# A change to a kernel

A Trainium2 kernel in raw Bass. Each change is traced through the code before it is run; then its result is given, and at the end why.

## The inputs

The reference program's inputs, by name, type and shape:

~~~text
x: float32 [16, 512, 128]
adj: float32 [512, 512]
L0_gnn_alpha_train: float32 [512]
L0_gnn_w: float32 [128, 128]
L0_gnn_d: float32 [128]
L0_gnn_fc_in_w: float32 [128, 128]
L0_gnn_fc_in_b: float32 [128]
L1_gnn_W_lin: float32 [128, 128]
L1_gnn_W_val: float32 [128, 128]
L1_gnn_a: float32 [4, 32]
L1_gnn_W_out: float32 [128, 128]
L1_gnn_src: int32 [256]
L1_gnn_dst: int32 [256]
~~~

## The kernel

This version passes the check below. Parts that the changes do not touch are left out, as marked.

~~~python
from contextlib import ExitStack
from math import comb
import concourse.bass as bass
from concourse import mybir
ALU = mybir.AluOpType
ACT = mybir.ActivationFunctionType
AX_X = mybir.AxisListType.X
F32 = mybir.dt.float32
F32R = mybir.dt.float32r
BF16 = mybir.dt.bfloat16
I32 = mybir.dt.int32
U32 = mybir.dt.uint32
P = 128
STEPS = 8
DT = 1.0 / STEPS
POW = 3
# ... lines 17 to 21 left out
def gnn_two_layers(nc, x, adj, alpha, w, d, fc_w, fc_b, W_lin, W_val, a, W_out, src, dst, out):
    B, N, D = x.shape
    E = src.shape[0]
    HEADS, DH = a.shape
    NT = N // P
    ET = E // P
    GB = 4
    NG = B // GB
    W = GB * D
    GH = GB * HEADS
    BLOCKS = (STEPS + POW) // POW
    assert D == P and N == NT * P and E == 2 * P and NT == 4 and BLOCKS == 3 and W == 512
    with ExitStack() as ctx:
        def sb(name, shape, dt=F32, where=ctx):
            return where.enter_context(nc.sbuf_tensor(name, shape, dt))
# ... lines 37 to 39 left out
        MT = [sb(f"MT{j}_{k}", [P, NT, N], F32R) for j in (1, 2, 3) for k in ("hi", "lo")]
        M1h, M1l, M2h, M2l, M3h, M3l = MT
        Zh = sb("Zh", [P, POW, BLOCKS * D], F32R)
        Zl = sb("Zl", [P, POW, BLOCKS * D], F32R)
        TB = sb("TB", [P, NT, D])
# ... lines 45 to 48 left out
        ident = sb("ident", [P, P])
# ... lines 50 to 64 left out
        Vh = sb("Vh", [P, 2, POW, N], F32R)
        Vl = sb("Vl", [P, 2, POW, N], F32R)
# ... lines 67 to 71 left out
        with ExitStack() as before:
            lr = sb("lr", [P, 2 * E], F32, before)
# ... lines 74 to 76 left out
        with ExitStack() as early:
            A = sb("A", [P, NT, N], F32, early)
            Mf = sb("Mf", [P, NT, NT, P], F32, early)
            Mh = sb("Mh", [P, NT, NT, P], F32R, early)
            Ml = sb("Ml", [P, NT, NT, P], F32R, early)
            stack = sb("stack", [P, STEPS + 1, 2 * D + 1], F32, early)
            wraw = sb("wraw", [P, 4, D], F32, early)
            feat = sb("feat", [P, 4, D], F32, early)
# ... lines 85 to 97 stand in the diff
            keyrow = sb("keyrow", [P, E], F32, middle_scope)
            nrow = sb("nrow", [P, 2, E], F32, middle_scope)
        B2h = sb("B2h", [P, NT, W], F32R)
        B2l = sb("B2l", [P, NT, W], F32R)
        B1 = sb("B1", [P, NT, W])
        Ch = sb("Ch", [P, NT, W], F32R)
        Cl = sb("Cl", [P, NT, W], F32R)
        Gh = sb("Gh", [P, 2, 2 * E], F32R)
# ... lines 106 to 112 stand in the diff
        small = lr[:, 3 * P:3 * P + 32]
        tiny = lr[:, 3 * P + 32:3 * P + 64]
        norm2 = sb("norm2", [P, 2, GB * NT])
        carrier = sb("carrier", [P, 1])
        colf = tiny[:, 0:2 * ET].rearrange("p (t s) -> p t s", s=2)
        keycol, rank = tiny[:, 4:4 + ET], tiny[:, 6:6 + ET]
        ncol = tiny[:, 8:8 + 2 * ET].rearrange("p (t s) -> p t s", s=2)
        hm = tiny[:, 16:16 + 2 * HEADS]
        logb = lr[:, 3 * P + 64:3 * P + 64 + ET * GH].rearrange("p (t b) -> p t b", t=ET)
        icol = lr[:, 3 * P + 96:3 * P + 96 + 2 * ET].bitcast(I32).rearrange("p (s t) -> p s t", t=ET)
        flat = lr[:, 3 * P + 104:3 * P + 104 + ET].bitcast(U32)
# ... lines 124 to 131 stand in the diff
        names = """ld_alpha ld_w ld_stack ld_cols ld_idx ld_l1 ld_a vv_free iota_done
            sig_done m_step m_done m_hi m_lo_first m_lo_rest mt_mm mt_hi mt_lo z_step r_mm r_sb st_mm st_sb
            zt_done zt_mm zk_hi zk_lo ln1_step ln1_var ln1_std ln1_done w_mm3 w_hi w_lo id_done
            tb_step tb_mm u_sb bb_sb tb_hi tb_lo tb_out tb_added
            ed_step ed_mm ed_sb ed_flat ed_pick ed_picked ed_log ed_done lg_mm
# ... lines 137 to 140 left out
        S = type("Semaphores", (), {n: sem(n) for n in names})
# ... lines 142 to 156 left out
        def ht(t):
            return (lrt if t % 2 else lr)[:, :]
        HW = W // 2
# ... lines 160 to 196 left out
        def part(t):
            return slice(t * P, (t + 1) * P)
        block = ctx.enter_context(nc.Block())
        @block.sync
        def _(sp):
# ... lines 202 to 207 left out
            sp.dma_start(small[:, 5:6], a.rearrange("h (e o) -> (h e) o", o=1)).then_inc(S.ld_a, 16)
# ... lines 209 to 224 left out
        def _(pool):
# ... lines 226 to 230 left out
            pool.iota(small[:, 8:8 + ET], [[1, ET]], base=0, channel_multiplier=ET, **exact).then_inc(S.iota_done, 1)
            pool.iota(small[:, 12:12 + HEADS], [[-DH, HEADS]], base=0, channel_multiplier=1, **exact).then_inc(S.iota_done, 1)
# ... lines 233 to 243 left out
            def add_bias(g):
                for t in range(NT):
                    if t == 0:
                        pool.wait_ge(S.z_lo, g * (GB * NT) + GB * NT)
                    pool.tensor_tensor(xg(g, None, t), xg(g, None, t), TB[:, t:t + 1, :].to_broadcast([P, GB, D]),
                                       ALU.add).then_inc(S.tb_added, 1)
            def x0_norm(g, b):
# ... lines 251 to 256 left out
                pool.tensor_tensor(xo, xo, rstd1[:, bass.ds(n, NT), None].to_broadcast([P, NT, D]), ALU.mult).then_inc(S.x0_t, 1)
# ... lines 258 to 267 left out
            pool.wait_ge(S.tb_out, 1)
# ... lines 269 to 273 left out
        def _(pe):
            def product(o, ah, al, bh, bl, start, stop):
                pe.matmul(o, ah, bh, start=start, stop=False)
                pe.matmul(o, ah, bl, start=False, stop=False)
                return pe.matmul(o, al, bh, start=False, stop=stop)
            def setup_features():
                pe.wait_ge(S.id_done, 1)
                pe.wait_ge(S.ld_w, 16)
                pe.transpose(PZ[0][:, 0:P], wraw[:, 0, :], ident[:, :]).then_inc(S.r_mm, 1)
# ... lines 283 to 285 left out
            def setup_power(i):
# ... lines 287 to 291 left out
                pe.matmul(PZ[1][:, 0:2 * D + 1], R, stack[:, i - 1, :], start=True, stop=True).then_inc(S.st_mm, 1)
            def setup_transposes(t0, t1):
                for t in range(t0, t1):
                    pe.wait_ge(S.m_done, t + 1)
                    for c in range(NT):
                        mm = pe.transpose((PV + PA)[c][:, part(t)], Mf[:, t, c, :], ident[:, :])
                        if t == NT - 1:
                            mm.then_inc(S.mt_mm, 1)
            def setup_square(j, c0, c1):
                inh, inl = (M1h, M1l) if j == 2 else (M2h, M2l)
                for c in range(c0, c1):
                    if j == 3 and c == 3:
                        pe.wait_ge(S.v_lo, 2 * POW)
                    for t in range(NT):
                        if j == 2 and t % 2 == 0:
                            setup_power(2 * c + t // 2 + 1)
                        if c == 0:
                            if j == 2:
                                pe.wait_ge(S.m_lo_rest if t // 2 else S.m_lo_first, t % 2 + 1)
                            pe.wait_ge(S.mt_lo, NT * (j - 2) + t + 1)
                        mm = product((PL + PA)[c][:, :], Mh[:, t, c, :], Ml[:, t, c, :], inh[:, t, :], inl[:, t, :],
                                     t == 0, t == NT - 1)
                    mm.then_inc(S.mt_mm, 1)
            def setup_z():
                for i in range(BLOCKS):
                    if i == 0:
                        pe.wait_ge(S.zt_done, 1)
                        pe.wait_ge(S.w_lo, 1)
                    for j in range(POW):
                        mm = pe.transpose((PZ + PV)[i][:, part(j)], ztk(POW * i + j), ident[:, :])
                    mm.then_inc(S.zt_mm, 1)
            def setup_weights():
                pe.wait_ge(S.ld_l1, 48)
# ... lines 325 to 360 stand in the diff
                pe.wait_ge(S.tb_out, 1)
                for s in range(2):
                    for t in range(ET):
                        mm = pe.matmul(PL[0][:, s * E:(s + 1) * E], ecolb[:, s, t, :], perm[:, t, :], start=(t == 0), stop=(t == ET - 1))
                for r in range(ET):
                    for t in range(ET):
                        mm = pe.matmul(PL[1][:, 2 * r:2 * r + 2], perm[:, t, part(r)], colf[:, t, :], start=(t == 0), stop=(t == ET - 1))
                mm.then_inc(S.ed_mm, 1)
            def setup_logs():
                pe.wait_ge(S.ed_log, 2)
                for t in range(ET):
                    mm = pe.matmul(PL[0][0:GH, part(t)], logb[:, t, :], ident[:, :], start=True, stop=True)
                mm.then_inc(S.lg_mm, 1)
            def powers(g, b, j0=0, j1=POW):
                n = g * GB + b
                if j0 == 0:
                    pe.wait_ge(S.x0_lo, n + 1)
                xs = b % 2
                for j in range(j0, j1):
                    i = g * (GB * POW) + (b * POW + j)
                    o = VB[j]
                    if not (type(g) is int and g == 0 and b == 0):
                        pe.wait_ge(S.v_lo, i - 2)
                        if b == 0 and j == 2:
                            pe.wait_ge(S.a2_out, g * NT)
                    elif j == 2:
                        pe.wait_ge(S.mt_lo, 2 * NT)
                    for t in range(NT):
                        if j == 0:
                            pe.matmul(o[:, part(t)], x0h[:, xs, t, :], identr[:, :], start=True, stop=False)
                            mm = pe.matmul(o[:, part(t)], x0l[:, xs, t, :], identr[:, :], start=False, stop=True)
                        else:
                            mh, ml = (M1h, M1l) if j == 1 else (M2h, M2l)
                            mm = product(o[:, :], x0h[:, xs, t, :], x0l[:, xs, t, :], mh[:, t, :], ml[:, t, :],
                                         t == 0, t == NT - 1)
                    mm.then_inc(S.v_mm, 1)
            def blocks(g, b):
                for t in range(NT):
                    i = g * (GB * NT) + (b * NT + t)
                    if type(g) is int and g == 0 and b == 0 and t < 2:
                        pe.wait_ge(S.zk_lo, BLOCKS)
                    else:
                        pe.wait_ge(S.z_lo, i - 1)
                    o = PZ[t % 2][:, 0:BLOCKS * D]
                    for j in range(POW):
                        if t == 0:
                            pe.wait_ge(S.v_lo, g * (GB * POW) + (b * POW + j + 1))
                        mm = product(o, Vh[:, b % 2, j, part(t)], Vl[:, b % 2, j, part(t)], Zh[:, j, :], Zl[:, j, :],
                                     j == 0, j == POW - 1)
                    mm.then_inc(S.z_mm, 1)
# ... lines 411 to 431 left out
            def gather(g, b, last=False):
                if last:
                    pe.wait_ge(E_.x1, NT + b + 1)
                if b == 2 and not last:
                    pe.wait_ge(S.u_lr, g * 2 + 1)
                elif b == 3 and not last:
                    pe.wait_ge(S.q_cp, g * 2 + 1)
                o = gather_bank(b, last)
                for t in range(NT):
                    if last and b % 2 == 0:
                        pe.wait_ge(E_.h_lo, NT * (b // 2) + t + 1)
                    elif b == 0:
                        pe.wait_ge(S.h_lo, g * NT + (t + 1))
                    pe.matmul(o, Ch[:, t, part(b)], gat[:, t, :], start=(t == 0), stop=False)
                    mm = pe.matmul(o, Cl[:, t, part(b)], gat[:, t, :], start=False, stop=(t == NT - 1))
                mm.then_inc(S.g_mm, 1)
            def project(g, p, last=False):
# ... lines 449 to 453 left out
                product(ub[:, :], linh[:, :], linl[:, :], gh[:, :, 0:E], gl[:, :, 0:E], True, True).then_inc(S.u_mm, 1)
                product(qb[:, :], valh[:, :], vall[:, :], gh[:, :, E:2 * E], gl[:, :, E:2 * E], True, True).then_inc(S.q_mm, 1)
# ... lines 456 to 485 left out
            def scatter(g, t, spare):
# ... lines 487 to 490 left out
                for r in range(ET):
# ... lines 492 to 495 left out
                    mm = pe.matmul(o, scat[:, r, part(t)], Gl[:, r, :], start=False, stop=(r == ET - 1))
                mm.then_inc(S.s_mm, 1)
            def end_cube(h):
                for t in range(NT):
                    if h == 0 and t == 0:
                        pe.wait_ge(S.a1_sum, NG * NT - 1)
                        pe.wait_ge(S.v_lo, NG * GB * POW)
                    if h:
                        pe.wait_ge(E_.x1, t + 1)
                    for m in range(NT):
                        if h == 0 and t == 0:
                            pe.wait_ge(S.c_lo, (NG - 1) * NT + m + 1)
                        mm = product(end_cube_bank(t)[:, 0:HW], M3h[:, m, part(t)], M3l[:, m, part(t)],
                                     Ch[:, m, half(h)], Cl[:, m, half(h)], m == 0, m == NT - 1)
                    mm.then_inc(E_.a_mm, 1)
            def end_scatter(h):
                for t in range(NT):
# ... lines 513 to 515 left out
                    for r in range(ET):
                        if t == 0 or (t == 2 and h == 0):
                            pe.wait_ge(E_.y_lo, h * ET + r + 1)
                        pe.matmul(o, scat[:, r, part(t)], Gh[:, r, half(h)], start=(r == 0), stop=False)
                        mm = pe.matmul(o, scat[:, r, part(t)], Gl[:, r, half(h)], start=False, stop=(r == ET - 1))
                    mm.then_inc(E_.s_mm, 1)
            def first_body():
                powers(0, 0)
                powers(0, 1)
                setup_square(3, 0, NT - 1)
# ... lines 526 to 538 stand in the diff
                for stage in (1, 2):
                    for t in range(NT):
                        cube(0, t, stage)
                        if stage == 2 and t == 1:
                            setup_logs()
            def body(g, last):
# ... lines 545 to 547 left out
                blocks(g, 0)
                powers(g, 2, 0, 2)
                gather(l, 0)
                gather(l, 1)
                powers(g, 2, 2, 3)
                project(l, 0)
                blocks(g, 1)
                scores(l, 0)
                gather(l, 2)
                gather(l, 3)
                powers(g, 3)
                project(l, 1)
                blocks(g, 2)
                scores(l, 1)
                blocks(g, 3)
# ... lines 563 to 601 left out
        def _(act):
            def copy(o, i):
                return act.activation(o, i, ACT.Copy)
            def x0_round(g, b):
                n = g * GB + b
                act.wait_ge(S.x0_t, n + 1)
                if not (type(g) is int and g == 0 and b < 2):
                    act.wait_ge(S.v_mm, n * POW - POW)
                act.activation(x0h[:, b % 2, :, :].rearrange("p t d -> p (t d)"), xt[:, :], ACT.Relu).then_inc(S.x0_hi, 1)
            def powers(g, b, j0=0, j1=POW):
                n = g * GB + b
                for j in range(j0, j1):
                    act.wait_ge(S.v_mm, g * (GB * POW) + (b * POW + j + 1))
                    if j == 0 and not (type(g) is int and g == 0 and b < 2):
                        act.wait_ge(S.z_mm, n * NT - NT)
                    copy(Vh[:, b % 2, j, :], VB[j][:, :]).then_inc(S.v_hi, 1)
            def blocks(g, b, t0=0, t1=NT):
                for t in range(t0, t1):
                    act.wait_ge(S.z_mm, g * (GB * NT) + (b * NT + t + 1))
                    if b == 0 and t == 0:
                        if type(g) is int and g == 0:
                            act.wait_ge(S.mt_mm, 3 * NT)
                            act.wait_ge(S.tb_step, 2)
                            act.wait_ge(S.zt_done, 1)
                        else:
                            act.wait_ge(S.c_lo, g * NT)
                            act.wait_ge(S.a1_mm, g * NT)
                    copy(B1[:, t, part(b)], PZ[t % 2][:, D:2 * D])
                    copy(B2h[:, t, part(b)], PZ[t % 2][:, 2 * D:3 * D]).then_inc(S.z_hi, 1)
            def middle(g, t):
# ... lines 632 to 634 left out
                copy(Ch[:, t, :], B1[:, t, :]).then_inc(S.c_hi, 1)
# ... lines 636 to 643 left out
            def gather(g, b, last=False):
                act.wait_ge(S.g_mm, g * GB + (b + 1))
                if b == 2 and not last:
                    act.wait_ge(S.q_mm, g * 2 + 1)
                copy(gathered(b // 2, last)[0][:, b % 2, :], gather_bank(b, last)).then_inc(S.g_hi, 1)
            def project(g, p, last=False):
# ... lines 650 to 653 left out
                copy(vv[:, 2 * p:2 * p + 2, :].rearrange("p b e -> p (b e)"), qb[:, :]).then_inc(S.q_cp, 1)
# ... lines 655 to 657 left out
            def attention_round(g):
                act.wait_ge(S.att_full, g + 1)
                copy(atth[:, :], sm[1][:, :]).then_inc(S.att_hi, 1)
# ... lines 661 to 664 left out
            def edge_out(g, t):
                if t == 0:
                    act.wait_ge(S.y_mm, g * 2 + 2)
                copy(Gh[:, t, :], PL[t][:, :]).then_inc(S.y_hi, 1)
# ... lines 669 to 678 left out
            def end_attention(h):
                _, full, _, hi_, _ = end_softmax(h)
                act.wait_ge(end_full[h], 1)
                copy(hi_, full).then_inc(S.att_hi, 1)
            def end_edges(h):
                for t in range(ET):
                    if t == 0:
                        act.wait_ge(S.y_mm, (NG - 1) * 2 + h + 1)
                    copy(Gh[:, t, half(h)], project_banks(h, True)[t][:, half(h)]).then_inc(E_.y_hi, 1)
            def setup():
                act.dma_start(small[:, 0:NT], alpha.rearrange("(p t) -> p t", t=NT)).then_inc(S.ld_alpha, 16)
                act.dma_start(wraw[:, 0, :], w).then_inc(S.ld_w, 16)
                act.dma_start(small[:, 4:5], d.rearrange("(p o) -> p o", o=1)).then_inc(S.ld_cols, 16)
                act.dma_start(stack[:, 0, 0:D], fc_w).then_inc(S.ld_stack, 16)
                act.dma_start(stack[:, 0, 2 * D:2 * D + 1], fc_b.rearrange("(p o) -> p o", o=1)).then_inc(S.ld_stack, 16)
                act.wait_ge(S.ld_alpha, 16)
                act.activation(small[:, 16:16 + NT], small[:, 0:NT], ACT.Sigmoid).then_inc(S.sig_done, 1)
                for t in range(NT):
                    act.wait_ge(S.m_done, t + 1)
                    copy(Mh[:, t, :, :], Mf[:, t, :, :]).then_inc(S.m_hi, 1)
                for c in range(NT):
                    act.wait_ge(S.mt_mm, c + 1)
                    copy(M1h[:, c, :], (PV + PA)[c][:, :]).then_inc(S.mt_hi, 1)
# ... lines 702 to 718 left out
                for i, m3 in enumerate((linh, valh, outh)):
                    copy(m3[:, :], PZ[0][:, part(i)]).then_inc(S.w_hi, 1)
            def stack_copy(i):
                act.wait_ge(S.st_mm, i)
                copy(stack[:, i, :], PZ[1][:, 0:2 * D + 1]).then_inc(S.st_sb, 1)
            def square_copy(j, c):
                act.wait_ge(S.mt_mm, NT * (j - 1) + c + 1)
                copy((M2h if j == 2 else M3h)[:, c, :], (PL + PA)[c][:, :]).then_inc(S.mt_hi, 1)
            def first_std(g):
                act.wait_ge(S.ln1_var, g + 1)
                act.activation(lnw[:, 4, :], lnw[:, 3, :], ACT.Sqrt).then_inc(S.ln1_std, 1)
            def setup_z():
# ... lines 731 to 750 stand in the diff
            def first_body():
                powers(0, 0)
                powers(0, 1)
                for c in range(NT - 1):
                    square_copy(3, c)
                x0_round(0, 2)
                setup_z()
# ... lines 758 to 773 stand in the diff
                blocks(0, 3)
                for t in range(NT):
                    middle(0, t)
                setup_logs()
                x0_round(1, 1)
                second_std(0)
            def body(g, last):
# ... lines 781 to 788 left out
                blocks(g, 0, 0, 2)
                second_round(l, 2)
                blocks(g, 0, 2, 4)
# ... lines 792 to 794 left out
                gather(l, 0)
                gather(l, 1)
                powers(g, 2, 2, 3)
                project(l, 0)
                blocks(g, 1)
                if not last:
                    x0_round(g + 1, 0)
                gather(l, 2)
# ... lines 803 to 808 left out
                blocks(g, 3, 1, 4)
# ... lines 810 to 830 left out
                end_round(0, t)
            gather(l, 0, True)
            end_sqrt(1)
            gather(l, 1, True)
            end_round(1, 0)
            end_round(1, 1)
# ... lines 837 to 844 stand in the diff
            end_exponent(1)
            weigh(l, 0, True)
            end_attention(1)
            end_edges(0)
            weigh(l, 1, True)
            end_edges(1)
        @block.vector
        def _(dve):
            def tt(o, x_, y_, op):
                return dve.tensor_tensor(o, x_, y_, op)
            def ts(o, x_, s1, s2, op0, op1=None):
                return dve.tensor_scalar(o, x_, s1, s2, op0, op1) if op1 is not None else dve.tensor_scalar(o, x_, s1, s2, op0)
            def stt(o, x_, s, y_, op0, op1):
                return dve.scalar_tensor_tensor(out=o, in0=x_, scalar=s, in1=y_, op0=op0, op1=op1)
            def low(o, v, hi):
                return tt(o, v, hi.bitcast(F32), ALU.subtract)
            def norm_mean(count, step, var, mean_out, cols=slice(0, GB * NT)):
                st = stats[:, cols, :]
                me, ve, mo, vo = st[:, :, 1], st[:, :, 2], st[:, :, 4], st[:, :, 5]
                tt(lnw[:, 0, cols], me, mo, ALU.add)
                tt(lnw[:, 1, cols], me, mo, ALU.subtract)
                tt(lnw[:, 2, cols], ve, vo, ALU.add).then_inc(step, 1)
                dve.wait_ge(step, count + 1)
                tt(lnw[:, 1, cols], lnw[:, 1, cols], lnw[:, 1, cols], ALU.mult)
                ts(mean_out, lnw[:, 0, cols], 0.5, None, ALU.mult).then_inc(step, 1)
                dve.wait_ge(step, count + 2)
                stt(lnw[:, 2, cols], lnw[:, 1, cols], D / 4.0, lnw[:, 2, cols], ALU.mult, ALU.add).then_inc(step, 1)
                dve.wait_ge(step, count + 3)
                ts(lnw[:, 3, cols], lnw[:, 2, cols], 1.0 / D, LN_EPS, ALU.mult, ALU.add).then_inc(var, 1)
            def norm_rstd(g, count, step, std, rstd_out, cols=slice(0, GB * NT)):
# ... lines 875 to 877 left out
                tt(lnw[:, 0, cols], lnw[:, 5, cols], lnw[:, 5, cols], ALU.mult).then_inc(step, 1)
                dve.wait_ge(step, count + 5)
                tt(lnw[:, 0, cols], lnw[:, 0, cols], lnw[:, 3, cols], ALU.mult).then_inc(step, 1)
                dve.wait_ge(step, count + 6)
                ts(lnw[:, 0, cols], lnw[:, 0, cols], -0.5, 1.5, ALU.mult, ALU.add).then_inc(step, 1)
                dve.wait_ge(step, count + 7)
                tt(rstd_out, lnw[:, 5, cols], lnw[:, 0, cols], ALU.mult).then_inc(step, 1)
# ... lines 885 to 913 left out
            def powers(g, b, j0=0, j1=POW):
                for j in range(j0, j1):
                    dve.wait_ge(S.v_hi, g * (GB * POW) + (b * POW + j + 1))
                    low(Vl[:, b % 2, j, :], VB[j][:, :], Vh[:, b % 2, j, :]).then_inc(S.v_lo, 1)
            def blocks(g, b, t0=0, t1=NT):
                for t in range(t0, t1):
                    dve.wait_ge(S.z_hi, g * (GB * NT) + (b * NT + t + 1))
                    tt(xg(g, b, t), PZ[t % 2][:, 0:D], xg(g, b, t), ALU.add)
                    low(B2l[:, t, part(b)], PZ[t % 2][:, 2 * D:3 * D], B2h[:, t, part(b)]).then_inc(S.z_lo, 1)
            def middle_sum(g, t):
                dve.wait_ge(S.a1_mm, g * NT + (t + 1))
                tt(B1[:, t, :], PA[t % 2][:, :], B1[:, t, :], ALU.add).then_inc(S.a1_sum, 1)
            def middle_low(g, t):
                dve.wait_ge(S.c_hi, g * NT + (t + 1))
                low(Cl[:, t, :], B1[:, t, :], Ch[:, t, :]).then_inc(S.c_lo, 1)
            def first_layer(g, t):
                dve.wait_ge(S.tb_added, g * NT + (t + 1))
                dve.wait_ge(S.a2_mm, g * NT + (t + 1))
                tt(xg(g, None, t), PA[t % 2][:, :].rearrange("p (b d) -> p b d", b=GB), xg(g, None, t), ALU.add).then_inc(S.a2_out, 1)
# ... lines 933 to 954 left out
            def gather(g, b, last=False):
                dve.wait_ge(S.g_hi, g * GB + (b + 1))
                gh, gl = gathered(b // 2, last)
                low(gl[:, b % 2, :], gather_bank(b, last), gh[:, b % 2, :]).then_inc(S.g_lo, 1)
            def leaky(g, p, last=False):
                dve.wait_ge(S.u_t, g * 2 + (p + 1))
                tt(leaked(p, last), project_banks(p, last)[0][:, :], sloped(p, last), ALU.max).then_inc(S.u_lr, 1)
# ... lines 962 to 964 left out
            def softmax_max(g):
                dve.wait_ge(S.e_mm, g * 2 + 2)
                tt(sm[0][:, :], PA[0][0:GH, 0:E], lgrow[:, :], ALU.add).then_inc(S.soft_step, 1)
                dve.wait_ge(S.soft_step, g * SOFT + 1)
                scan(sm[1][:, :], far[:, 0:E], sm[0][:, :], LEAST, ALU.add, ALU.max).then_inc(S.soft_step, 1)
            def softmax_shift(g):
                dve.wait_ge(S.soft_step, g * SOFT + 2)
                scan(sm[2][:, ::-1], far[:, 1:E + 1][:, ::-1], sm[1][:, ::-1], LEAST, ALU.add, ALU.max).then_inc(S.soft_step, 1)
                dve.wait_ge(S.soft_step, g * SOFT + 3)
                tt(sm[1][:, :], sm[0][:, :], sm[2][:, :], ALU.subtract).then_inc(S.e_shift, 1)
            def softmax_sum(g, step):
                if step == 0:
                    dve.wait_ge(S.e_exp, g + 1)
                    scan(sm[0][:, :], same[:, 0:E], sm[2][:, :], 0.0, ALU.mult, ALU.add).then_inc(S.soft_step, 1)
                else:
                    dve.wait_ge(S.soft_step, g * SOFT + 4)
                    scan(sm[1][:, ::-1], same[:, 1:E + 1][:, ::-1], sm[0][:, ::-1], 0.0, ALU.mult, ALU.max).then_inc(S.soft_step, 1)
            def softmax_divide(g, half):
                dve.wait_ge(S.soft_step, g * SOFT + 5 + half)
                dve.reciprocal(sm[0][:, half * P:(half + 1) * P], sm[1][:, half * P:(half + 1) * P]).then_inc(S.soft_step, 1)
                if half:
                    dve.wait_ge(S.soft_step, g * SOFT + 7)
                    tt(sm[1][:, :], sm[2][:, :], sm[0][:, :], ALU.mult).then_inc(S.att_full, 1)
            def attention_low(g):
                dve.wait_ge(S.att_hi, g + 1)
                low(attl[:, :], sm[1][:, :], atth[:, :]).then_inc(S.attn_ready, 1)
            def weigh(g, p, last=False):
                dve.wait_ge(S.bc_mm, g * 2 + (p + 1))
                v = vv[:, 2 * p:2 * p + 2, :].rearrange("p b e -> p (b e)")
                tt(v, spread_bank(p, last)[:, :], v, ALU.mult).then_inc(S.av_f, 1)
            def weigh_low(g, p, last=False):
                dve.wait_ge(S.av_hi, g * 2 + (p + 1))
                hi_, lo_ = weighted(p, last)
                low(lo_, vv[:, 2 * p:2 * p + 2, :].rearrange("p b e -> p (b e)"), hi_).then_inc(S.av_lo, 1)
            def edge_out(g, t):
                dve.wait_ge(S.y_hi, g * ET + (t + 1))
                low(Gl[:, t, :], PL[t][:, :], Gh[:, t, :]).then_inc(S.y_lo, 1)
            def second_layer(g, t, spare=False):
                dve.wait_ge(S.s_mm, g * NT + (t + 1))
                tt(xg(g, None, t), scatter_bank(t, spare)[:, :].rearrange("p (b d) -> p b d", b=GB), xg(g, None, t), ALU.add).then_inc(S.s_out, 1)
            def end_first(h, t):
# ... lines 1006 to 1008 left out
                tt(xh(h, t), pairs(end_cube_bank(t)[:, 0:HW]), xh(h, t), ALU.add).then_inc(E_.x1, 1)
# ... lines 1010 to 1029 left out
            def end_soft(h, step):
                r0, r1, r2, hi_, lo_ = end_softmax(h)
                done = end_steps[h]
                if step == 0:
                    dve.wait_ge(S.e_mm, (NG - 1) * 2 + h + 1)
                    tt(r0, PA[h][0:GH, 0:E], lgrow[:, :], ALU.add).then_inc(done, 1)
                elif step == 1:
                    dve.wait_ge(done, 1)
                    scan(r1, far[:, 0:E], r0, LEAST, ALU.add, ALU.max).then_inc(done, 1)
                elif step == 2:
                    dve.wait_ge(done, 2)
                    scan(r2[:, ::-1], far[:, 1:E + 1][:, ::-1], r1[:, ::-1], LEAST, ALU.add, ALU.max).then_inc(done, 1)
                elif step == 3:
                    dve.wait_ge(done, 3)
                    tt(r1, r0, r2, ALU.subtract).then_inc(end_shift[h], 1)
                elif step == 4:
                    dve.wait_ge(end_exp[h], 1)
                    scan(r0, same[:, 0:E], r2, 0.0, ALU.mult, ALU.add).then_inc(done, 1)
                elif step == 5:
                    dve.wait_ge(done, 4)
                    scan(r1[:, ::-1], same[:, 1:E + 1][:, ::-1], r0[:, ::-1], 0.0, ALU.mult, ALU.max).then_inc(done, 1)
                elif step == 6:
                    dve.wait_ge(done, 5)
                    dve.reciprocal(r0, r1).then_inc(done, 1)
                elif step == 7:
                    dve.wait_ge(done, 6)
                    tt(r1, r2, r0, ALU.mult).then_inc(end_full[h], 1)
                else:
                    dve.wait_ge(S.att_hi, NG - 1 + h + 1)
                    low(lo_, r1, hi_).then_inc(S.attn_ready, 1)
            def end_edges(h):
                for t in range(ET):
                    dve.wait_ge(E_.y_hi, h * ET + t + 1)
                    low(Gl[:, t, half(h)], project_banks(h, True)[t][:, half(h)], Gh[:, t, half(h)]).then_inc(E_.y_lo, 1)
            def end_second(h, t):
                dve.wait_ge(E_.s_mm, h * NT + t + 1)
                tt(xh(h, t), pairs(end_scatter_bank(h, t)[:, 0:HW]), xh(h, t), ALU.add).then_inc(E_.s_out, 1)
            def setup():
                dve.wait_ge(S.iota_done, 1)
                ts(ident[:, :], idgrid, 0.0, None, ALU.is_equal).then_inc(S.id_done, 1)
                ts(stack[:, 0, D:2 * D], idgrid, 0.0, None, ALU.is_equal).then_inc(S.r_sb, 1)
# ... lines 1071 to 1073 left out
                ts(ccol[:, :], small[:, 16:16 + NT], -DT / 2, 1.0 - DT, ALU.mult, ALU.add).then_inc(S.m_step, 1)
                for t in range(NT):
# ... lines 1076 to 1083 left out
                    ts(Mf[:, t, :, :], A[:, t, :].rearrange("p (q c) -> p c q", c=NT), scol_col[:, t:t + 1], None, ALU.mult).then_inc(S.m_step, 1)
                    if t == 0:
                        dve.wait_ge(S.ld_cols, 16)
                        ts(small[:, 20:21], small[:, 4:5], 0.0, 1.0, ALU.max, ALU.min).then_inc(S.z_step, 1)
                    if t % 2:
                        for u in (t - 1, t):
                            dve.wait_ge(S.m_step, 2 + u)
                            stt(Mf[:, u, u, :], ident[:, :], ccol[:, u:u + 1], Mf[:, u, u, :], ALU.mult, ALU.add).then_inc(S.m_done, 1)
                dve.wait_ge(S.r_mm, 2)
                dve.tensor_copy(R, PZ[0][:, P:2 * P]).then_inc(S.r_sb, 1)
                for t in (2, 3):
                    dve.wait_ge(S.m_hi, t + 1)
                    low(Ml[:, t, :, :], Mf[:, t, :, :], Mh[:, t, :, :]).then_inc(S.m_lo_rest, 1)
                for c in range(NT):
                    dve.wait_ge(S.mt_hi, c + 1)
                    low(M1l[:, c, :], (PV + PA)[c][:, :], M1h[:, c, :]).then_inc(S.mt_lo, 1)
                dve.wait_ge(S.iota_done, 8)
                ts(selr[:, :, :], sel, 0.0, None, ALU.is_equal).then_inc(S.vv_free, 1)
# ... lines 1102 to 1116 left out
                for i, (lo_, hi_) in enumerate(((linl, linh), (vall, valh), (outl, outh))):
                    mm = low(lo_[:, :], PZ[0][:, part(i)], hi_[:, :])
                mm.then_inc(S.w_lo, 1)
            def square_low(j, c):
                dve.wait_ge(S.mt_hi, (j - 1) * NT + c + 1)
                lo_, hi_ = (M2l, M2h) if j == 2 else (M3l, M3h)
                low(lo_[:, c, :], (PL + PA)[c][:, :], hi_[:, c, :]).then_inc(S.mt_lo, 1)
            def setup_zt(i):
                if i < 0:
                    dve.wait_ge(S.st_sb, STEPS)
                    dve.wait_ge(S.vv_free, 1)
                    for k in range(STEPS + 1):
                        last = ts(ztk(k), stack[:, STEPS - k, 0:D], float(comb(STEPS, k)), None, ALU.mult)
                else:
                    dve.wait_ge(S.z_step, i + 2)
                    for k in range(STEPS - i):
# ... lines 1133 to 1141 stand in the diff
                    dve.wait_ge(S.zk_hi, i + 1)
                    low(Zl[:, :, part(i)], (PZ + PV)[i][:, 0:POW * D].rearrange("p (j d) -> p j d", j=POW), Zh[:, :, part(i)]).then_inc(S.zk_lo, 1)
# ... lines 1144 to 1168 stand in the diff
                    dve.tensor_copy(rowf[:, :], irow[:, 0, :])
                    dve.tensor_copy(colf, icol.rearrange("p s t -> p t s")).then_inc(S.ed_step, 1)
                    dve.wait_ge(S.ed_step, 1)
                    stt(keyrow[:, :], rowf[:, :], float(E), egrid, ALU.mult, ALU.add)
                    stt(keycol, colf[:, :, 0], float(E), small[:, 8:8 + ET], ALU.mult, ALU.add).then_inc(S.ed_step, 1)
                elif step == 1:
                    dve.wait_ge(S.ed_step, 2)
                    for t in range(ET):
                        mm = ts(perm[:, t, :], keyrow[:, :], keycol[:, t:t + 1], None, ALU.is_lt)
                    mm.then_inc(S.ed_step, 1)
                elif step == 2:
                    dve.wait_ge(S.ed_step, 3)
                    for t in range(ET):
                        mm = dve.tensor_reduce(rank[:, t:t + 1], perm[:, t, :], AX_X, ALU.add)
                    mm.then_inc(S.ed_step, 1)
                else:
                    dve.wait_ge(S.ed_step, 4)
                    for t in range(ET):
                        ts(perm[:, t, :], egrid, rank[:, t:t + 1], None, ALU.is_equal)
                    for s in range(2):
                        for t in range(ET):
                            mm = ts(ecolb[:, s, t, :], ident[:, :], 0.0, colf[:, t, s:s + 1], ALU.mult, ALU.add)
                    mm.then_inc(S.ed_step, 1)
            def setup_edges(step):
                if step == 0:
                    dve.wait_ge(S.ed_mm, 1)
                    dve.tensor_copy(nrow[:, :, :].rearrange("p s e -> p (s e)"), PL[0][:, :])
                    dve.tensor_copy(ncol, PL[1][:, 0:2 * ET].rearrange("p (t s) -> p t s", s=2)).then_inc(S.ed_sb, 1)
                    dve.wait_ge(S.ed_sb, 1)
                    stt(flat, ncol[:, :, 0], float(N), ncol[:, :, 1], ALU.mult, ALU.add).then_inc(S.ed_flat, 1)
# ... lines 1199 to 1212 left out
                else:
# ... lines 1214 to 1217 left out
                    ts(hm[:, HEADS:2 * HEADS], small[:, 12:12 + HEADS], float(DH - 1), small[:, 5:6], ALU.is_le, ALU.mult).then_inc(S.ed_sb, 1)
# ... lines 1219 to 1222 left out
            def setup_logs():
                dve.wait_ge(S.ed_picked, 16 * ET)
                ts(picked[:, :], picked[:, :], LOG_EPS, None, ALU.add).then_inc(S.ed_log, 1)
# ... lines 1226 to 1229 left out
            def setup_logs_out():
                dve.wait_ge(S.lg_mm, 1)
                dve.tensor_copy(lgrow[:, :], PL[0][0:GH, 0:E]).then_inc(S.ed_done, 1)
            def first_body():
# ... lines 1234 to 1254 left out
                setup_z()
                square_low(3, 3)
                setup_ones()
                for t in range(NT):
                    blocks(0, 0, t, t + 1)
# ... lines 1260 to 1265 stand in the diff
                x0_low(0, 3)
# ... lines 1267 to 1278 stand in the diff
                powers(0, 3, 1, 2)
                setup_edges_rank(3)
# ... lines 1281 to 1287 stand in the diff
                first_mean(3)
                setup_edges(0)
                blocks(0, 3, 0, 1)
                first_rstd(3)
                blocks(0, 3, 1, 2)
                setup_edges(1)
                blocks(0, 3, 2, 4)
# ... lines 1295 to 1413 left out
            gather(l, 0, True)
            second_layer(l - 1, 0, True)
            end_rstd(1)
            gather(l, 1, True)
# ... lines 1418 to 1423 left out
            end_norm(1, 2)
            end_norm(1, 3)
            end_low(1, 2)
            end_soft(0, 0)
            end_low(1, 3)
# ... lines 1429 to 1437 stand in the diff
            end_soft(0, 6)
            leaky(l, 1, True)
            end_soft(1, 0)
            end_soft(1, 1)
            end_soft(0, 7)
            end_soft(1, 2)
            end_soft(0, 8)
            end_soft(1, 3)
            weigh(l, 0, True)
            end_soft(1, 4)
            weigh_low(l, 0, True)
            end_soft(1, 5)
            end_soft(1, 6)
            end_soft(1, 7)
            end_edges(0)
            end_soft(1, 8)
# ... lines 1454 to 1479 left out
~~~

## The check

Each version is built for the chip and then run in the instruction-level simulator with its race detector on. The run must end, and the outputs must be finite and agree with the reference within bounds. A version can fail by a data race, a semaphore race, a deadlock, NaN or inf, wrong values, a read of memory that it has not written, or a refusal by the build. The simulator fills memory that was never written with NaN and refuses most reads of bytes that still belong to an earlier tile.

## Change 1, to the kernel above

~~~diff
--- before.py
+++ after.py
@@ -85,13 +85,13 @@
             irow = sb("irow", [P, 2, E], I32, early)
         sel = vv[0:GH, 0:2, :].rearrange("p b (c e) -> p (b c) e", e=P)
         with ExitStack() as middle_scope:
-            sb("skip", [P, 3 * NT * W], F32, middle_scope)
-            bb = sb("bb", [P, NT, BLOCKS * D], F32, middle_scope)
-            tbh = sb("tbh", [P, NT, D], F32R, middle_scope)
-            tbl = sb("tbl", [P, NT, D], F32R, middle_scope)
-            crow = sb("crow", [POW, BLOCKS * D], F32, middle_scope)
-            onesr = sb("onesr", [P, N], F32R, middle_scope)
-            rowsel = sb("rowsel", [P, POW, P], F32R, middle_scope)
+            sb("skip", [P, 5 * NT * W - 736], F32, middle_scope)
+            U = sb("U", [P, NT, 4 * BLOCKS], F32, middle_scope)
+            Uh = sb("Uh", [P, NT, 4], F32R, middle_scope)
+            Ul = sb("Ul", [P, NT, 4], F32R, middle_scope)
+            onesr = sb("onesr", [P, 4], F32R, middle_scope)
+            urow = sb("urow", [4 * BLOCKS, N], F32, middle_scope)
+            crow = sb("crow", [4 * BLOCKS, D], F32, middle_scope)
             ecolb = sb("ecolb", [P, 2, ET, P], F32, middle_scope)
             perm = sb("perm", [P, ET, E], F32, middle_scope)
             rowf = sb("rowf", [P, E], F32, middle_scope)
@@ -106,7 +106,6 @@
         Gl = sb("Gl", [P, 2, 2 * E], F32R)
         wT, wTd, R = feat[:, 0, :], feat[:, 1, :], feat[:, 2, :]
         zt = vv[:, :, :].rearrange("p b e -> p (b e)")
-        urow = zt[0:POW, 0:N]
         nodegrid = lrt[:, :]
         egrid = lr[:, 0:E]
         idgrid = lr[:, E:E + P]
@@ -124,8 +123,7 @@
         picked = lr[:, 3 * P + 108:3 * P + 108 + ET]
         def ztk(k):
             return zt[:, k * D:(k + 1) * D] if k < STEPS else feat[:, 3, :]
-        def ccols(i):
-            return small[:, 22 + POW * i:22 + POW * (i + 1)]
+        ccols = lr[:, 3 * P + 112:3 * P + 112 + 4 * BLOCKS]
         bank = [ctx.enter_context(nc.psum_tensor(f"bank{i}", [P, 512], F32)) for i in range(8)]
         PV, PZ, PA, PL = bank[0:2], bank[2:4], bank[4:6], bank[6:8]
         VB = PV + PA[1:2]
@@ -325,36 +323,33 @@
                 for i in range(3):
                     mm = pe.transpose(PZ[0][:, part(i)], wraw[:, 1 + i, :], ident[:, :])
                 mm.then_inc(S.w_mm3, 1)
+            def setup_bias_columns():
+                pe.wait_ge(S.tb_step, 3)
+                pe.wait_ge(S.mt_lo, 2 * NT)
+                for t in range(NT):
+                    for j, parts in enumerate(((M1h, M1l), (M2h, M2l))):
+                        o = PL[0][:, 8 * t + 4 * j:8 * t + 4 * j + 4]
+                        for n in range(2 * NT):
+                            mm = pe.matmul(o, parts[n // NT][:, n % NT, part(t)], onesr[:, :], start=(n == 0), stop=(n == 2 * NT - 1))
+                mm.then_inc(S.tb_mm, 1)
+            def setup_bias_cube(i):
+                pe.wait_ge(S.mt_lo, 3 * NT)
+                pe.wait_ge(S.tb_lo, i)
+                for t in range(NT):
+                    for m in range(NT):
+                        mm = product(PL[i % 2][:, 4 * t:4 * t + 4], M3h[:, m, part(t)], M3l[:, m, part(t)],
+                                     Uh[:, m, :], Ul[:, m, :], m == 0, m == NT - 1)
+                mm.then_inc(S.tb_mm, 1)
             def setup_bias_rows():
-                pe.wait_ge(S.tb_step, 3)
-                pe.wait_ge(S.w_lo, 1)
-                pe.wait_ge(S.mt_lo, 2 * NT)
-                n = 0
-                for j, parts in enumerate(([onesr[:, :]], [M1h, M1l], [M2h, M2l])):
-                    for m in parts:
-                        for t in range(NT if j else 1):
-                            rhs = m[:, t, :] if j else onesr[:, :]
-                            mm = pe.matmul(PL[0][:, :], rowsel[:, j, :], rhs, start=(n == 0), stop=(n == 4 * NT))
-                            n += 1
+                pe.wait_ge(S.u_sb, BLOCKS)
+                for t in range(NT):
+                    mm = pe.transpose(PL[0][0:4 * BLOCKS, part(t)], U[:, t, :], ident[:, :])
                 mm.then_inc(S.tb_mm, 1)
-                pe.wait_ge(S.mt_lo, 3 * NT)
-                for i in range(BLOCKS):
-                    mm = pe.transpose(PL[1][0:POW, part(i)], ccols(i), ident[:, :])
-                mm.then_inc(S.tb_mm, 1)
-            def setup_bias_blocks():
-                pe.wait_ge(S.u_sb, 2)
-                for t in range(NT):
-                    if t >= 2:
-                        pe.wait_ge(S.bb_sb, t - 1)
-                    pe.matmul(PL[t % 2][:, 0:BLOCKS * D], urow[:, part(t)], crow[:, :], start=True, stop=True).then_inc(S.tb_mm, 1)
-            def setup_bias_cube(r):
-                if r == 0:
-                    pe.wait_ge(S.bb_sb, NT)
-                pe.wait_ge(S.tb_lo, r + 1)
-                for t in range(NT):
-                    for m in range(NT):
-                        mm = product(PL[r][:, part(t)], M3h[:, m, part(t)], M3l[:, m, part(t)],
-                                     tbh[:, m, :], tbl[:, m, :], m == 0, m == NT - 1)
+                pe.transpose(PL[1][0:4 * BLOCKS, 0:D], ccols, ident[:, :]).then_inc(S.tb_mm, 1)
+            def setup_bias_sum():
+                pe.wait_ge(S.u_sb, BLOCKS + 2)
+                for t in range(NT):
+                    mm = pe.matmul(PL[0][:, part(t)], urow[:, part(t)], crow[:, :], start=True, stop=True)
                 mm.then_inc(S.tb_mm, 1)
             def setup_edges():
                 pe.wait_ge(S.ed_step, 5)
@@ -526,13 +521,15 @@
                 setup_z()
                 setup_square(3, NT - 1, NT)
                 blocks(0, 0)
+                setup_bias_columns()
+                powers(0, 2)
+                setup_bias_cube(1)
+                blocks(0, 1)
+                setup_bias_cube(2)
+                powers(0, 3, 0, 2)
                 setup_bias_rows()
-                powers(0, 2)
-                setup_bias_blocks()
-                blocks(0, 1)
-                setup_bias_cube(0)
-                powers(0, 3)
-                setup_bias_cube(1)
+                powers(0, 3, 2, 3)
+                setup_bias_sum()
                 blocks(0, 2)
                 setup_edges()
                 blocks(0, 3)
@@ -731,20 +728,23 @@
                 for i in range(BLOCKS):
                     act.wait_ge(S.zt_mm, i + 1)
                     copy(Zh[:, :, part(i)], (PZ + PV)[i][:, 0:POW * D].rearrange("p (j d) -> p j d", j=POW)).then_inc(S.zk_hi, 1)
+            def setup_bias_columns(i):
+                act.wait_ge(S.tb_mm, i + 1)
+                if i == 0:
+                    copy(U[:, :, 1:3], PL[0][:, 0:8 * NT].rearrange("p (t j q) -> p t j q", t=NT, q=4)[:, :, :, 0]).then_inc(S.u_sb, 1)
+                else:
+                    copy(U[:, :, 4 * i:4 * i + 4], PL[i % 2][:, 0:4 * NT].rearrange("p (t j) -> p t j", t=NT)).then_inc(S.u_sb, 1)
+                if i < BLOCKS - 1:
+                    act.wait_ge(S.u_sb, i + 1)
+                    copy(Uh[:, :, :], U[:, :, 4 * i:4 * i + 4]).then_inc(S.tb_hi, 1)
             def setup_bias_rows():
-                act.wait_ge(S.tb_mm, 1)
-                copy(urow, PL[0][0:POW, :]).then_inc(S.u_sb, 1)
-                act.wait_ge(S.tb_mm, 2)
-                copy(crow[:, :], PL[1][0:POW, 0:BLOCKS * D]).then_inc(S.u_sb, 1)
-            def setup_bias_blocks():
-                for t in range(NT):
-                    act.wait_ge(S.tb_mm, 3 + t)
-                    copy(bb[:, t, :], PL[t % 2][:, 0:BLOCKS * D]).then_inc(S.bb_sb, 1)
-                act.wait_ge(S.bb_sb, NT)
-                copy(tbh[:, :, :], bb[:, :, 2 * D:3 * D]).then_inc(S.tb_hi, 1)
-            def setup_bias_again():
-                act.wait_ge(S.tb_step, 4)
-                copy(tbh[:, :, :], TB[:, :, :]).then_inc(S.tb_hi, 1)
+                act.wait_ge(S.tb_mm, BLOCKS + 1)
+                copy(urow[:, :], PL[0][0:4 * BLOCKS, :]).then_inc(S.u_sb, 1)
+                act.wait_ge(S.tb_mm, BLOCKS + 2)
+                copy(crow[:, :], PL[1][0:4 * BLOCKS, 0:D]).then_inc(S.u_sb, 1)
+            def setup_bias_sum():
+                act.wait_ge(S.tb_mm, BLOCKS + 3)
+                copy(TB[:, :, :], PL[0][:, :].rearrange("p (t d) -> p t d", t=NT)).then_inc(S.tb_out, 1)
             def setup_logs():
                 act.wait_ge(S.ed_log, 1)
                 act.activation(picked[:, :], picked[:, :], ACT.Ln).then_inc(S.ed_pick, 1)
@@ -758,16 +758,18 @@
                 square_copy(3, NT - 1)
                 for t in range(NT):
                     blocks(0, 0, t, t + 1)
-                setup_bias_rows()
+                setup_bias_columns(0)
                 first_std(1)
                 powers(0, 2)
                 x0_round(0, 3)
-                setup_bias_blocks()
+                setup_bias_columns(1)
                 blocks(0, 1)
+                setup_bias_columns(2)
                 first_std(2)
-                powers(0, 3, 0, 1)
-                setup_bias_again()
-                powers(0, 3, 1, 3)
+                powers(0, 3, 0, 2)
+                setup_bias_rows()
+                powers(0, 3, 2, 3)
+                setup_bias_sum()
                 x0_round(1, 0)
                 blocks(0, 2)
                 first_std(3)
@@ -837,8 +839,8 @@
             project(l, 0, True)
             end_round(1, 2)
             end_round(1, 3)
+            gather(l, 2, True)
             end_exponent(0)
-            gather(l, 2, True)
             gather(l, 3, True)
             project(l, 1, True)
             end_attention(0)
@@ -1133,9 +1135,10 @@
                         last = stt(ztk(k), stack[:, i, D:2 * D], DT * comb(i + k, k), ztk(k), ALU.mult, ALU.add)
                 last.then_inc(S.z_step if i < STEPS - 1 else S.zt_done, 1)
             def setup_ccols():
+                dve.memset(ccols.rearrange("p (i j) -> p i j", j=4)[:, :, POW:4], 0.0)
                 for k in range(STEPS + 1):
-                    mm = ts(ccols(k // POW)[:, k % POW:k % POW + 1], stack[:, STEPS - k, 2 * D:2 * D + 1],
-                            float(comb(STEPS, k)), None, ALU.mult)
+                    n = 4 * (k // POW) + k % POW
+                    mm = ts(ccols[:, n:n + 1], stack[:, STEPS - k, 2 * D:2 * D + 1], float(comb(STEPS, k)), None, ALU.mult)
                 mm.then_inc(S.tb_step, 1)
             def setup_z():
                 for i in range(BLOCKS):
@@ -1144,25 +1147,12 @@
             def setup_ones():
                 dve.wait_ge(S.tb_step, 1)
                 dve.memset(onesr[:, :].bitcast(F32), 1.0)
-                for j in range(POW):
-                    mm = dve.memset(rowsel[:, j, :].bitcast(F32), 0.0)
-                mm.then_inc(S.tb_step, 1)
-                for j in range(POW):
-                    if j == 0:
-                        dve.wait_ge(S.tb_step, 2)
-                    mm = dve.memset(rowsel[:, j, j:j + 1].bitcast(F32), 1.0 if j else 1.0 / P)
-                mm.then_inc(S.tb_step, 1)
-            def setup_bias_first():
-                dve.wait_ge(S.tb_hi, 1)
-                low(tbl[:, :, :], bb[:, :, 2 * D:3 * D], tbh[:, :, :]).then_inc(S.tb_lo, 1)
-            def setup_bias_again():
-                dve.wait_ge(S.tb_mm, 3 + NT)
-                tt(TB[:, :, :], PL[0][:, :].rearrange("p (t d) -> p t d", t=NT), bb[:, :, D:2 * D], ALU.add).then_inc(S.tb_step, 1)
-                dve.wait_ge(S.tb_hi, 2)
-                low(tbl[:, :, :], TB[:, :, :], tbh[:, :, :]).then_inc(S.tb_lo, 1)
-            def setup_bias_last():
-                dve.wait_ge(S.tb_mm, 4 + NT)
-                tt(TB[:, :, :], PL[1][:, :].rearrange("p (t d) -> p t d", t=NT), bb[:, :, 0:D], ALU.add).then_inc(S.tb_out, 1)
+                dve.memset(U[:, :, 0:4], 0.0).then_inc(S.tb_step, 1)
+                dve.wait_ge(S.tb_step, 2)
+                dve.memset(U[:, :, 0:1], 1.0).then_inc(S.tb_step, 1)
+            def setup_bias_low(i):
+                dve.wait_ge(S.tb_hi, i + 1)
+                low(Ul[:, :, :], U[:, :, 4 * i:4 * i + 4], Uh[:, :, :]).then_inc(S.tb_lo, 1)
             def setup_edges_rank(step):
                 if step == 0:
                     dve.wait_ge(S.ld_idx, 64)
@@ -1260,6 +1250,7 @@
                     first_stats(1, t)
                 first_mean(1)
                 powers(0, 2, 0, 1)
+                setup_bias_low(0)
                 first_rstd(1)
                 x0_norm(0, 3)
                 powers(0, 2, 1, 2)
@@ -1267,12 +1258,12 @@
                 setup_edges_rank(0)
                 powers(0, 2, 2, 3)
                 setup_edges_rank(1)
-                setup_bias_first()
                 for t in range(NT):
                     blocks(0, 1, t, t + 1)
                     first_stats(2, t)
+                    if t == 0:
+                        setup_bias_low(1)
                 first_mean(2)
-                setup_bias_again()
                 powers(0, 3, 0, 1)
                 first_rstd(2)
                 setup_edges_rank(2)
@@ -1281,7 +1272,6 @@
                 x0_norm(1, 0)
                 powers(0, 3, 2, 3)
                 x0_low(1, 0)
-                setup_bias_last()
                 for t in range(NT):
                     blocks(0, 2, t, t + 1)
                     first_stats(3, t)
@@ -1429,9 +1419,9 @@
             end_soft(0, 1)
             second_layer(l - 1, 2, True)
             end_soft(0, 2)
+            gather(l, 2, True)
+            end_soft(0, 3)
             second_layer(l - 1, 3, True)
-            end_soft(0, 3)
-            gather(l, 2, True)
             end_soft(0, 4)
             gather(l, 3, True)
             end_soft(0, 5)
~~~

### Trace

Step 1. Hunks in order.
- Scope: skip becomes 5*NT*W-736 words. U, Uh, Ul, onesr[P,4], urow[12,N] and crow[12,D] replace bb, tbh, tbl, the old crow/onesr and rowsel. ecolb, perm, rowf, keyrow and nrow shift.
- The `urow` alias of zt is dropped. `ccols` becomes lr[:, 496:508].
- PE: setup_bias_columns, cube(i), rows and sum use PL[0], PL[1], tb_mm, u_sb and tb_lo. Their places in first_body change.
- ACT: columns(i), rows and sum use u_sb, tb_hi and tb_out. TB is now written by ACT.
- ACT tail: gather(l,2,True) goes ahead of end_exponent(0).
- DVE: ccols gains a memset, setup_ones is rewritten, setup_bias_low(i) is added, and the old bias functions go.
- DVE tail: gather(l,2,True) and end_soft(0,3) go ahead of second_layer(l-1,3).

Step 2. Layout, in words from the scope start.
- Early: A 0, Mf 2048, Mh 4096, Ml 6144, stack 8192 (2313, ending near 10512 with padding), wraw to 11024, feat to 11536, irow to 12048.
- Middle: skip ends at 9504, U 9504, Uh 9552, Ul 9568, onesr 9584. urow and crow end at 10228 to 10240, depending on padding. ecolb, perm, rowf, keyrow and nrow follow, ending at or below 12288.
- Late: B2h, B2l, B1, Ch and Cl fill 0..10240. Gh and Gl end at 12288.

The scope therefore does not grow past its old end, and space is not a question.

Step 3. Do the new tensors destroy live early data? U through crow lie on stack rows 5 to 7. The PE reads of stack end with st_mm 8. setup_zt(-1) waits `S.st_sb, STEPS` before DVE reads the stack. setup_z waits zk_hi, which follows zt_mm and zt_done, so the zt reads are over. The ccols reads are closed by `dve.wait_ge(S.tb_step, 1)`, the first line of setup_ones. ACT's first write to U follows tb_mm 1, and PE waited tb_step 3 before that. These overlaps are ordered.

Step 4. Does keyrow (about 11520..11776) hit irow[:,0,:] at 11536..11792 while that is being read? rowf, ending at 11520, is copied from irow first. The following copy increments ed_step, and `dve.wait_ge(S.ed_step, 1)` stands before the keyrow write. rowf covers the end of wTd, R and part of feat[3]. The last PE reads of wTd and R precede st_sb 8, and feat[3] is transposed before zt_mm 3, which DVE passed in setup_z. irow[:,1,:] starts at 11792, clear of keyrow. Its load belongs to the ld_idx wait at step 0.

Step 5. Late overlays. Cl covers U through crow and is first written by middle_low(0,t). That waits for a chain through PE's cube(0,t,1), which comes after setup_bias_sum. Matmuls complete in program order, so the urow/crow reads are over. nrow and ecolb against Gh/Gl: `gather` in body, their first writer, comes far behind the setup_edges reads. The middle lines of setup_edges are left out.

Step 6. Is the new ccols place free and fully written? lr has 512 columns. With HEADS=4 (suggested by small[:,12:12+HEADS] ahead of 16), logb ends at 480, icol is 480..484, flat 488..490 and picked 492..494. ccols is 496..508. The memset fills columns 3, 7 and 11. k=0 gives n=0, k=4 gives 5, k=8 gives 10, so all twelve are written. The uses of lr in the omitted lines cannot be seen.

Step 7. Values. Old row j was the column sum of M_j, with row 0 equal to P*(1/P)=1. New: lhsT M1h[:, n, part(t)] against ones, n=0..3 high and 4..7 low, gives the same sums in PL[0] at 8t+4j. The view `[:, :, :, 0]` of "t j q" picks 8t and 8t+4 into U columns 1 and 2. Column 0 is 1 and column 3 is 0. Cube: U_i = M3 applied to U_{i-1} by the same product form. TB = sum over 4i+j of U times c equals the old nested sum. urow^T crow contracts over 12 partitions. Names and order match.

Step 8. Semaphore counts. tb_mm: columns 1, cube(1) 2, cube(2) 3, rows 4 and 5, sum 6. ACT waits 1, 2, 3, 4, 5, 6. u_sb: 1, 2, 3 from columns, 4 and 5 from rows. PE waits 3 and 5. tb_hi and tb_lo reach 2, and cube(1) waits tb_lo 1, cube(2) tb_lo 2. tb_step: 1, 2, 3, with the largest printed wait 3. The ACT wait on tb_step 2 in blocks(0,0) is met by the U memset, ahead of DVE's blocks. Each has one incrementing engine.

Step 9. Reuse of Uh and Ul. At i=1 ACT rewrites Uh after tb_mm 2, and cube(1) waited tb_lo 1, so both PE's and DVE's reads are done. Ul is rewritten after tb_hi 2, itself after tb_mm 2. The read of U[:, :, 0:4] into Uh has `act.wait_ge(S.u_sb, i + 1)`. DVE's column 0 reached ACT through tb_step 3 and tb_mm 1.

Step 10. PSUM. Columns write PL[0], last holding square(3,0). The printed wait is only mt_lo 8, but tb_step 3 comes from setup_ones, after `square_low(3, 3)`. square_low(3,0) sits in omitted lines, ordered ahead if its count comes first. Cube(1) on PL[1] waits mt_lo 12. Cube(2) on PL[0] waits tb_lo 2, past u_sb 1. Rows wait u_sb 3, freeing both banks. Sum waits u_sb 5, past the urow copy. setup_edges waits tb_out, past the TB copy. Every group in a bank closes before the next start, so clearing has_written costs nothing: the PSUM page says bits are cleared, not data. Only written columns are read: 0:32, 0:16, partitions 0:12, or for the sum the whole of PL[0].

Step 11. Operand legality. Transposes give [12,128] fp32 outputs from U[:, t, :] and ccols. F32R moving operands are four wide, unit step, with F32R stationary ones. Outputs are fp32 in one bank. The Trainium skill does not give a minimum width for float32r.

Step 12. Cyclic waits in first_body? DVE low(0) needs tb_hi 1, which ACT gives before its powers(0,2). DVE's powers(0,2,0,1) before it needs v_hi, and ACT's first_std(1) needs first_mean(1), already issued. ACT columns(1) needs cube(1), needing tb_lo 1 and v_lo 6. DVE low(1), after blocks(0,1,0), needs ACT columns(1), placed before ACT blocks(0,1). PE blocks t=2 needs only z_lo 5. Cube(2) then runs, and ACT columns(2) gets tb_mm 3. PE rows need u_sb 3, given before ACT's powers(0,3,0,2). PE's last power needs v_lo 9. tb_out now comes before x0_round(1,0), so Pool's wait only gets easier. No cycle.

Step 13. Tail. ACT gather(2) needs g_mm; PE's printed gather waits are x1 and h_lo up to 8, met by end_low(1,3). end_exponent(0) needs end_soft(0,3), which DVE now runs after gather(2), whose g_hi ACT gives first. This agrees. Could PE demand s_out of second_layer(l-1,3) before gather 2? The printed gather has no such wait; the PE tail is left out, so this stays a residual risk.

Step 14. Weighing. No printed line gives a fault. The riskiest new access is the DVE memset of U/onesr over stack rows, closed by `dve.wait_ge(S.tb_step, 1)` with the zk_hi waits. The next is the hoisted tail gather, closed by the printed waits only. The forecast is that the version passes.

Verdict before the run: it passes the check (chance of passing: 82 in 100).

### Result

The version passed the check.

## Why change 1 passed

A near version failed with a data race:

~~~text
RaceCondition: Single-core race (core 0)
WRITE(Cl) without proper synchronization with prior op READ(nrow) which is DVE instruction #305, but this WRITE is only synchronized with DVE instructions through #301.
Prior Instruction I-3539 : DVE TensorScalarPtr out=[dt.float32r@gat_set+1792:[[2048, 128], [1, 256]]] in=[dt.float32@nrow_set+256:[[512, 128], [1, 256]], dt.float32@nodecol_set+3:[[4, 128], [1, 1]]] op0=AluOpType.is_equal reverse0=False op1=AluOpType.bypass reverse1=False apply_transpose=False is_tensor_scalar_addr=False is_scalar_tensor_tensor=False is_tensor_tensor_scan=False negate_second_output=False  update:S[ed_sb]++1
[cut]
~~~

From that version to this one:

~~~diff
--- before.py
+++ after.py
@@ -86,5 +86,5 @@
         sel = vv[0:GH, 0:2, :].rearrange("p b (c e) -> p (b c) e", e=P)
         with ExitStack() as middle_scope:
-            sb("skip", [P, 3 * NT * W], F32, middle_scope)
+            sb("skip", [P, 5 * NT * W - 736], F32, middle_scope)
             U = sb("U", [P, NT, 4 * BLOCKS], F32, middle_scope)
             Uh = sb("Uh", [P, NT, 4], F32R, middle_scope)
~~~

The easiest place to break it was where the middle scope's last buffers fall. The late tensors reuse the same bytes. `B2h` to `Cl` take words 0 to 10240 per partition, with `Cl` at 8192 to 10240. `Gh` ends at 11264 and `Gl` at 12288.

The change removes large buffers ahead of `ecolb`, so `skip` must grow. The new buffers from `U` to `crow` take 724 words, or 736 if each is padded to 16 words (likely, given the constant). With `sb("skip", [P, 5 * NT * W - 736], F32, middle_scope)` they end at about 10240 and `nrow` lies at about 11776 to 12288, under `Gl`.

With `3 * NT * W` in the near version, the same sum puts `nrow` at about 8416 to 8928, inside `Cl`. Its message names that pair: WRITE(Cl) against READ(nrow) by DVE #305, with DVE synchronized only through #301. The prior instruction there builds `gat_set` from `nrow`. The writer's text is cut; the printed writer of `Cl` is `middle_low`, so likely that. By the message, the waits ahead of that write reach DVE only through #301, short of this read at #305.

In the passing version the first writer of `Gl` is DVE's `gather`, behind `dve.wait_ge(S.g_hi, g * GB + (b + 1))`. In the kernel before the change, the bigger buffers put `nrow` at 11520 to 12032, also under `Gl`. The deciding rule, an ordering between a read and a reuse of its bytes, comes from the message.

On a chip. No chip run of this version is shown, and a pass in the simulator leaves that open.

The trace in hindsight. The forecast was right, but its reasons only partly cover the risk. Steps 2 and 5 decided it: the layout, then `nrow` and `ecolb` set against `Gh`/`Gl`. Step 5 closed that pair with "far behind the setup_edges reads" and quoted no wait. Step 14 ranked the memsets over `stack` first; the near run shows that `nrow` was the sharper risk.

Step 2 is false in "The scope therefore does not grow past its old end". That end moves from 12032 to 12288 words with 16-word padding; it still stays within the end of `Gl`.

Step 6 guessed HEADS = 4 and could not see other uses of `lr`. Steps 5, 10 and 13 leaned on left-out lines. The pass settles those doubts for the simulator only.

To carry over. When buffers ahead of others in an overlaid scope shrink or vanish, recompute which later tensor each following buffer now lies under, and find the wait that orders its last read before that tensor's first write.
